# First full version of an adaLN block with chunked test-time-training attention and a top-2 MoE, written in raw Bass with hand-built semaphore queues

A Trainium2 kernel in raw Bass, reviewed for correctness before it was run.

## The reference

~~~python
import numpy as np
import jax
import jax.numpy as jnp
def _softmax(x, axis=-1):
    return jax.nn.softmax(x, axis=axis)
def _gelu(x):
    return jax.nn.gelu(x, approximate=True)
def _silu(x):
    return jax.nn.silu(x)
def _sigmoid(x):
    return jax.nn.sigmoid(x)
def _layernorm(x, axis=-1, eps=1e-05):
    m = jnp.mean(x, axis=axis, keepdims=True)
    v = jnp.var(x, axis=axis, keepdims=True)
    return (x - m) / jnp.sqrt(v + eps)
def _scatter_add(tgt, idx, src, axis=0):
    return tgt.at[idx].add(src)
def _segment_sum(src, seg, n):
    return jax.ops.segment_sum(src, seg, n)
kernel_name = 'mk_adaln_d1_jaxref_r4_089881'
def setup_inputs(seed: int=0):
    np.random.seed(seed)
    _w = jnp.asarray
    def _L0_attn_setup():
        import jax, jax.numpy as jnp
        import numpy as np
        B, L, DIM = (2, 1024, 512)
        HEAD_DIM = 128
        H = DIM // HEAD_DIM
        CHUNK = 128
        NS_STEPS = 2
        BASE_LR_INV = float(np.log(np.expm1(0.01)))
        def silu(x):
            return x * jax.nn.sigmoid(x)
        def silu_backprop(dy, x):
            s = jax.nn.sigmoid(x)
            return dy * s * (1.0 + x * (1.0 - s))
        def newtonschulz5(G, steps=NS_STEPS):
            a, b, c = (3.4445, -4.775, 2.0315)
            X = G.astype(jnp.bfloat16)
            X = X / (jnp.linalg.norm(X, axis=(1, 2), keepdims=True) + 1e-07)
            for _ in range(steps):
                A = X @ X.transpose(0, 2, 1)
                Bm = b * A + c * (A @ A)
                X = a * X + Bm @ X
            return X
        key = jax.random.key(seed)
        ks = jax.random.split(key, 8)
        gain = np.sqrt(2.0)
        x = jax.random.normal(ks[0], (B, L, DIM), jnp.float32)
        w0 = jax.random.normal(ks[1], (H, HEAD_DIM, HEAD_DIM), jnp.float32) * (gain / np.sqrt(HEAD_DIM))
        w1 = jax.random.normal(ks[2], (H, HEAD_DIM, HEAD_DIM), jnp.float32) * (gain / np.sqrt(HEAD_DIM))
        w2 = jax.random.normal(ks[3], (H, HEAD_DIM, HEAD_DIM), jnp.float32) * (gain / np.sqrt(HEAD_DIM))
        W_qkv = jax.random.normal(ks[4], (DIM, 3 * DIM), jnp.float32) / np.sqrt(DIM)
        W_lr = jax.random.normal(ks[5], (DIM, 3 * H), jnp.float32) / np.sqrt(DIM)
        b_lr = jnp.zeros((3 * H,), jnp.float32)
        W_proj = jax.random.normal(ks[6], (DIM, DIM), jnp.float32) / np.sqrt(DIM)
        onorm_w = jnp.ones((HEAD_DIM,), jnp.float32)
        return {'x': x, 'w0': w0, 'w1': w1, 'w2': w2, 'W_qkv': W_qkv, 'W_lr': W_lr, 'b_lr': b_lr, 'W_proj': W_proj, 'onorm_w': onorm_w}
    _L0_attn_in = _L0_attn_setup()
    def _L0_ffn_setup():
        import jax, jax.numpy as jnp
        import numpy as np
        TOP_K = 2
        SCALING = 2.0
        key = jax.random.key(seed)
        ks = jax.random.split(key, 10)
        B, S, H, I, E, R = (1, 128, 512, 256, 8, 16)
        w = 1.0 / np.sqrt(H)
        inp = {'x': jax.random.normal(ks[0], (B, S, H), jnp.float32), 'gate_weight': jax.random.normal(ks[1], (E, H), jnp.float32) * w, 'gate_lora_A': jax.random.normal(ks[2], (R, H), jnp.float32) * 0.02, 'gate_lora_B': jax.random.normal(ks[3], (E, R), jnp.float32) * 0.02, 'gate_up_proj': jax.random.normal(ks[4], (E, H, 2 * I), jnp.float32) * w, 'down_proj': jax.random.normal(ks[5], (E, I, H), jnp.float32) * (1.0 / np.sqrt(I)), 'gup_lora_A': jax.random.normal(ks[6], (E, R, H), jnp.float32) * 0.02, 'gup_lora_B': jax.random.normal(ks[7], (E, 2 * I, R), jnp.float32) * 0.02, 'down_lora_A': jax.random.normal(ks[8], (E, R, I), jnp.float32) * 0.02, 'down_lora_B': jax.random.normal(ks[9], (E, H, R), jnp.float32) * 0.02}
        return inp
    _L0_ffn_in = _L0_ffn_setup()
    _L0_c = _w((lambda *s: np.random.randn(*s).astype(np.float32) * 0.05)(1, 512))
    _L0_wmod = _w((lambda *s: np.random.randn(*s).astype(np.float32) * 0.05)(512, 6 * 512) * 512 ** (-0.5))
    _d = {'L0_attn_x': _L0_attn_in['x'], 'L0_attn_w0': _L0_attn_in['w0'], 'L0_attn_w1': _L0_attn_in['w1'], 'L0_attn_w2': _L0_attn_in['w2'], 'L0_attn_W_qkv': _L0_attn_in['W_qkv'], 'L0_attn_W_lr': _L0_attn_in['W_lr'], 'L0_attn_b_lr': _L0_attn_in['b_lr'], 'L0_attn_W_proj': _L0_attn_in['W_proj'], 'L0_attn_onorm_w': _L0_attn_in['onorm_w'], 'L0_ffn_gate_weight': _L0_ffn_in['gate_weight'], 'L0_ffn_gate_lora_A': _L0_ffn_in['gate_lora_A'], 'L0_ffn_gate_lora_B': _L0_ffn_in['gate_lora_B'], 'L0_ffn_gate_up_proj': _L0_ffn_in['gate_up_proj'], 'L0_ffn_down_proj': _L0_ffn_in['down_proj'], 'L0_ffn_gup_lora_A': _L0_ffn_in['gup_lora_A'], 'L0_ffn_gup_lora_B': _L0_ffn_in['gup_lora_B'], 'L0_ffn_down_lora_A': _L0_ffn_in['down_lora_A'], 'L0_ffn_down_lora_B': _L0_ffn_in['down_lora_B'], 'L0_c': _L0_c, 'L0_wmod': _L0_wmod}
    _x0 = _d['L0_attn_x']
    _d['L0_attn_x'] = jax.random.normal(jax.random.fold_in(jax.random.key(seed), 1), (1, 2048, 512), dtype=_x0.dtype)
    del _x0
    return _d
def reference(L0_attn_x, L0_attn_w0, L0_attn_w1, L0_attn_w2, L0_attn_W_qkv, L0_attn_W_lr, L0_attn_b_lr, L0_attn_W_proj, L0_attn_onorm_w, L0_ffn_gate_weight, L0_ffn_gate_lora_A, L0_ffn_gate_lora_B, L0_ffn_gate_up_proj, L0_ffn_down_proj, L0_ffn_gup_lora_A, L0_ffn_gup_lora_B, L0_ffn_down_lora_A, L0_ffn_down_lora_B, L0_c, L0_wmod):
    def _L0_attn_ref(x, w0, w1, w2, W_qkv, W_lr, b_lr, W_proj, onorm_w):
        import jax, jax.numpy as jnp
        import numpy as np
        B, L, DIM = (2, 1024, 512)
        HEAD_DIM = 128
        H = DIM // HEAD_DIM
        CHUNK = 128
        NS_STEPS = 2
        BASE_LR_INV = float(np.log(np.expm1(0.01)))
        def silu(x):
            return x * jax.nn.sigmoid(x)
        def silu_backprop(dy, x):
            s = jax.nn.sigmoid(x)
            return dy * s * (1.0 + x * (1.0 - s))
        def newtonschulz5(G, steps=NS_STEPS):
            a, b, c = (3.4445, -4.775, 2.0315)
            X = G.astype(jnp.bfloat16)
            X = X / (jnp.linalg.norm(X, axis=(1, 2), keepdims=True) + 1e-07)
            for _ in range(steps):
                A = X @ X.transpose(0, 2, 1)
                Bm = b * A + c * (A @ A)
                X = a * X + Bm @ X
            return X
        b, l, d = x.shape
        bh = b * H
        qkv = silu(x @ W_qkv)
        qkv = qkv.reshape(b, l, 3, H, HEAD_DIM).transpose(2, 0, 3, 1, 4).reshape(3, bh, l, HEAD_DIM)
        q, k, v = (qkv[0], qkv[1], qkv[2])
        q = q / (jnp.linalg.norm(q, axis=2, keepdims=True) + 1e-05)
        k = k / (jnp.linalg.norm(k, axis=2, keepdims=True) + 1e-05)
        lr = jax.nn.softplus(x @ W_lr + b_lr + BASE_LR_INV)
        lr = lr.reshape(b, l, 3, H, 1).transpose(2, 0, 3, 1, 4).reshape(3, bh, l, 1)
        lr0, lr1, lr2 = (lr[0], lr[1], lr[2])
        w0b = jnp.tile(w0, (b, 1, 1))
        w1b = jnp.tile(w1, (b, 1, 1))
        w2b = jnp.tile(w2, (b, 1, 1))
        w0n = jnp.linalg.norm(jax.lax.stop_gradient(w0b), axis=1, keepdims=True)
        w1n = jnp.linalg.norm(jax.lax.stop_gradient(w1b), axis=1, keepdims=True)
        w2n = jnp.linalg.norm(jax.lax.stop_gradient(w2b), axis=1, keepdims=True)
        nC = l // CHUNK
        def resh(t):
            return t.reshape(bh, nC, CHUNK, t.shape[-1]).transpose(1, 0, 2, 3)
        qc, kc, vc, l0c, l1c, l2c = map(resh, (q, k, v, lr0, lr1, lr2))
        def step(carry, inp):
            w0_, w1_, w2_ = carry
            qi, ki, vi, lr0i, lr1i, lr2i = inp
            gate = ki @ w0_
            hb = ki @ w2_
            sg = silu(gate)
            hidden = sg * hb
            dhidden = vi @ w1_.transpose(0, 2, 1)
            dhbm = dhidden * sg
            dgate = dhidden * hb
            dgba = silu_backprop(dgate, gate)
            w1g = newtonschulz5(jnp.einsum('bch,bcd->bhd', hidden * lr1i, vi))
            w0g = newtonschulz5(jnp.einsum('bcd,bch->bdh', ki * lr0i, dgba))
            w2g = newtonschulz5(jnp.einsum('bcd,bch->bdh', ki * lr2i, dhbm))
            w1_ = w1_ + w1g
            w0_ = w0_ + w0g
            w2_ = w2_ + w2g
            w0_ = w0_ / (jnp.linalg.norm(w0_, axis=1, keepdims=True) + 1e-05) * w0n
            w1_ = w1_ / (jnp.linalg.norm(w1_, axis=1, keepdims=True) + 1e-05) * w1n
            w2_ = w2_ / (jnp.linalg.norm(w2_, axis=1, keepdims=True) + 1e-05) * w2n
            oi = silu(qi @ w0_) * (qi @ w2_) @ w1_
            return ((w0_, w1_, w2_), oi)
        (_, _, _), out = jax.lax.scan(step, (w0b, w1b, w2b), (qc, kc, vc, l0c, l1c, l2c))
        out = out.transpose(1, 0, 2, 3).reshape(bh, l, HEAD_DIM)
        out = out * jax.lax.rsqrt(jnp.mean(out * out, axis=-1, keepdims=True) + 1e-05) * onorm_w
        out = out.reshape(b, H, l, HEAD_DIM).transpose(0, 2, 1, 3).reshape(b, l, d)
        return out @ W_proj
    def _L0_ffn_ref(x, gate_weight, gate_lora_A, gate_lora_B, gate_up_proj, down_proj, gup_lora_A, gup_lora_B, down_lora_A, down_lora_B):
        import jax, jax.numpy as jnp
        import numpy as np
        TOP_K = 2
        SCALING = 2.0
        B, S, H = x.shape
        xf = x.reshape(-1, H)
        gate_delta = SCALING * (gate_lora_B @ gate_lora_A)
        router_logits = xf @ gate_weight.T + xf @ gate_delta.T
        probs = jax.nn.softmax(router_logits.astype(jnp.float32), axis=-1)
        routing_weights, selected = jax.lax.top_k(probs, TOP_K)
        routing_weights = routing_weights / routing_weights.sum(-1, keepdims=True)
        routing_weights = routing_weights.astype(xf.dtype)
        gup = jnp.einsum('th,eho->teo', xf, gate_up_proj)
        gup = gup + SCALING * jnp.einsum('ter,eor->teo', jnp.einsum('th,erh->ter', xf, gup_lora_A), gup_lora_B)
        gates, h = jnp.split(gup, 2, axis=-1)
        h = jax.nn.silu(gates) * h
        out = jnp.einsum('tei,eih->teh', h, down_proj)
        out = out + SCALING * jnp.einsum('ter,ehr->teh', jnp.einsum('tei,eri->ter', h, down_lora_A), down_lora_B)
        out_sel = jnp.take_along_axis(out, selected[:, :, None], axis=1)
        y = jnp.einsum('tkh,tk->th', out_sel, routing_weights)
        return y.reshape(B, S, H)
    x = L0_attn_x
    mod = (_silu(L0_c) @ L0_wmod).reshape(L0_c.shape[0], 6, 1, -1)
    sa, ca, ga, sb, cb, gb = (mod[:, 0], mod[:, 1], mod[:, 2], mod[:, 3], mod[:, 4], mod[:, 5])
    ga = (2 * (ga >= 0) - 1) * jnp.maximum(jnp.abs(ga), 0.25)
    gb = (2 * (gb >= 0) - 1) * jnp.maximum(jnp.abs(gb), 0.25)
    h = _layernorm(x, axis=-1) * (1 + ca) + sa
    x = x + ga * _L0_attn_ref(h, L0_attn_w0, L0_attn_w1, L0_attn_w2, L0_attn_W_qkv, L0_attn_W_lr, L0_attn_b_lr, L0_attn_W_proj, L0_attn_onorm_w)
    h = _layernorm(x, axis=-1) * (1 + cb) + sb
    x = x + gb * _L0_ffn_ref(h, L0_ffn_gate_weight, L0_ffn_gate_lora_A, L0_ffn_gate_lora_B, L0_ffn_gate_up_proj, L0_ffn_down_proj, L0_ffn_gup_lora_A, L0_ffn_gup_lora_B, L0_ffn_down_lora_A, L0_ffn_down_lora_B)
    return x
_drawn_inputs = setup_inputs
def setup_inputs(seed=0):
    import zlib
    import numpy as np
    out = dict(_drawn_inputs(seed))
    spreads = {'L0_attn_b_lr': (0.0, 2.0), 'L0_attn_onorm_w': (1.0, 0.2)}
    factors = {'L0_ffn_gate_lora_A': 2.85,
     'L0_ffn_gate_lora_B': 2.835,
     'L0_ffn_gup_lora_A': 5.094,
     'L0_ffn_gup_lora_B': 5.049,
     'L0_ffn_down_lora_A': 8.0,
     'L0_ffn_down_lora_B': 8.0}
    for name, (base, spread) in spreads.items():
        noise = np.random.default_rng([zlib.crc32(name.encode()), seed]).standard_normal(out[name].shape)
        drawn = base * np.exp(spread * noise) if base else spread * noise
        out[name] = jnp.asarray(drawn.astype(out[name].dtype))
    for name, factor in factors.items():
        out[name] = (out[name] * factor).astype(out[name].dtype)
    return out
~~~

## The kernel

A first version; none has passed the check yet.

The kernel computes the whole block on one core: modulation, layer norm, fast-weight attention with two Newton–Schulz steps per chunk, projection, router and eight experts with LoRA folded into the weights. Each operation is recorded in a per-engine queue with the tokens it must wait for, and every operation raises its engine's semaphore by one. `apply_` of the previous chunk and `prep` of the next are interleaved into `ttt`, while PSUM banks rotate through a free list. Newton–Schulz runs on an unnormalised bf16 matrix, with the norm and the powers of `NSC` folded into later scalings.

~~~python
from contextlib import ExitStack
import numpy as np
import concourse.bass as bass
from concourse import mybir
F32 = mybir.dt.float32
BF16 = mybir.dt.bfloat16
U32 = mybir.dt.uint32
ALU = mybir.AluOpType
ACT = mybir.ActivationFunctionType
AX = mybir.AxisListType.X
NC = 16
H = 4
NE = 8
LNEPS = 1e-5
NSA, NSB, NSC = 3.4375, -4.78125, 2.03125
LRBASE = float(np.log(np.expm1(0.01)))
class Engine:
    def __init__(self, sem):
        self.sem, self.queue, self.count = sem, [], 0
    def play(self, eng):
        seen = {}
        for waits, issue, inc in self.queue:
            for sem, value in waits:
                if seen.get(id(sem), 0) < value:
                    eng.wait_ge(sem, value)
                    seen[id(sem)] = value
            ins = issue(eng)
            if inc is not None:
                ins.then_inc(*inc)
def adaln_block(nc, A, out, h2_dram):
    ctx = ExitStack()
    with ctx:
        def sb(name, shape, dt=F32):
            return ctx.enter_context(nc.sbuf_tensor("t_" + name, shape, dt))
        def sem(name):
            return ctx.enter_context(nc.semaphore(name))
        PE, DVE, SCA, POOL, SP = [Engine(sem("e_" + n)) for n in ("pe", "dve", "act", "pool", "sp")]
        def op(e, issue, *after):
            e.count += 1
            e.queue.append(([w for w in after if w is not None], issue, (e.sem, 1)))
            return (e.sem, e.count)
        dsems = {}
        def dma(e, name, dst, src, *after):
            if name not in dsems:
                dsems[name] = [sem("d_" + name), 0]
            s = dsems[name]
            waits = [w for w in after if w is not None]
            if s[1]:
                waits.append((s[0], s[1]))
            s[1] += 16
            e.queue.append((waits, lambda g: g.dma_start(dst, src), (s[0], 16)))
            return (s[0], s[1])
        wqkv = sb("wqkv", [128, 4, 1536])
        wproj = sb("wproj", [128, 4, 512])
        x1 = sb("x1", [128, NC, 512])
        ca_b, sa_b, cb_b, sb_b = [sb(n, [128, 512]) for n in ("ca_b", "sa_b", "cb_b", "sb_b")]
        ident = sb("ident", [128, 128])
        identb = sb("identb", [128, 128], BF16)
        ones = sb("ones", [128, 128])
        half = sb("half", [128, 16])
        mhalf = sb("mhalf", [128, 16])
        wlr = sb("wlr", [128, 4, 12])
        blr = sb("blr", [128, 12])
        gwm = sb("gwm", [128, 4, NE])
        gwlA = sb("gwlA", [16, 512])
        gwlB = sb("gwlB", [16, NE])
        onw = sb("onw", [128, 1])
        wn = sb("wn", [128, 3, H])
        route = sb("route", [128, NC, NE])
        iota8 = sb("iota8", [128, NE])
        W = [sb(f"W{i}", [128, 512]) for i in range(3)]
        WT = [sb(f"WT{i}", [128, 512]) for i in range(3)]
        NT = 27648
        arena = sb("arena", [128, NT])
        small = sb("small", [128, 1024])
        banks = [ctx.enter_context(nc.psum_tensor(f"bank{i}", [128, 512], F32)) for i in range(8)]
        block = ctx.enter_context(nc.Block())
        pos = [0]
        def at(n):
            o = pos[0]
            pos[0] += n
            assert pos[0] <= NT, pos[0]
            return arena[:, o:o + n]
        spos = [0]
        def sm(n):
            o = spos[0]
            spos[0] += n
            assert spos[0] <= 1024
            return small[:, o:o + n]
        def h4(ap):
            return ap.rearrange("p (h d) -> p h d", h=H)
        def bc(ap, n=128):
            return ap.unsqueeze(2).to_broadcast([ap.shape[0], ap.shape[1], n])
        free = [(i, None) for i in range(8)]
        def take():
            i, t = free.pop(0)
            return i, banks[i], t
        def give(i, t):
            free.append((i, t))
        def products(dst, pairs, after, start=True, stop=True):
            def issue(g):
                for n, (o, l, r) in enumerate(pairs):
                    m = g.matmul(o, l, r, start=True, stop=True)
                return m
            return op(PE, issue, *after)
        def heads(bank, lhs, rhs, *after):
            c = [slice(128 * h, 128 * h + 128) for h in range(H)]
            return products(bank, [(bank[:, s], lhs[:, s], rhs[:, s]) for s in c], after)
        def summed(dst, pairs, *after):
            def issue(g):
                for n, (l, r) in enumerate(pairs):
                    m = g.matmul(dst, l, r, start=(n == 0), stop=(n == len(pairs) - 1))
                return m
            return op(PE, issue, *after)
        def turned(bank, src, n, idn, *after):
            def issue(g):
                for k in range(n):
                    m = g.transpose(bank[:, 128 * k:128 * k + 128], src[:, 128 * k:128 * k + 128], idn)
                return m
            return op(PE, issue, *after)
        def act(dst, src, f, *after, scale=1.0, bias=0.0):
            return op(SCA, lambda g: g.activation(dst, src, f, scale=scale, bias=bias), *after)
        def acopy(dst, src, *after):
            return op(SCA, lambda g: g.copy(dst, src), *after)
        def tt(e, dst, a, b, o, *after):
            return op(e, lambda g: g.tensor_tensor(dst, a, b, o), *after)
        def ts(e, dst, a, s1, s2, o0, o1, *after):
            return op(e, lambda g: g.tensor_scalar(dst, a, s1, s2, o0, o1) if s2 is not None
                      else g.tensor_scalar(dst, a, s1, None, o0), *after)
        def stt(dst, a, s, b, o0, o1, *after):
            return op(DVE, lambda g: g.scalar_tensor_tensor(out=dst, in0=a, scalar=s, in1=b, op0=o0, op1=o1), *after)
        def rsum(dst, src, *after):
            return op(DVE, lambda g: g.tensor_reduce(dst, src, AX, ALU.add), *after)
        def recip(dst, src, *after):
            return op(DVE, lambda g: g.reciprocal(dst, src), *after)
        t_m0 = op(POOL, lambda g: g.memset(ident[:, :], 0.0))
        t_id = op(POOL, lambda g: g.affine_select(out=ident[:, :], in_=ident[:, :], compare_op=ALU.not_equal,
                                                  fill=1.0, base=0, pattern=[[-1, 128]], channel_multiplier=1), t_m0)
        t_half = op(POOL, lambda g: g.memset(half[:, :], 0.5))
        t_mhalf = op(POOL, lambda g: g.memset(mhalf[:, :], -0.5))
        t_io = None
        for j in range(NE):
            t_io = op(POOL, lambda g, j=j: g.memset(iota8[:, j:j + 1], float(j)))
        t_ones = op(DVE, lambda g: g.memset(ones[:, :], 1.0))
        t_idb = op(DVE, lambda g: g.tensor_copy(identb[:, :], ident[:, :]), t_id)
        base = pos[0]
        ccol = sm(4)
        tcol = sm(4)
        wm = [at(2048) for _ in range(6)]
        cbc = at(512)
        d_c = dma(SP, "c", ccol, A["c"])
        wmod_v = A["wmod"].rearrange("(k p) n -> p k n", p=128)
        ORDER = [1, 0, 2, 4, 3, 5]
        d_wm = {}
        def wmod_load(i):
            d_wm[i] = dma(SP, f"wm{i}", wm[i].rearrange("p (k n) -> p k n", k=4), wmod_v[:, :, 512 * i:512 * i + 512])
        for i in ORDER[:2]:
            wmod_load(i)
        d_x = []
        for c in range(NC):
            if c < 2:
                d_x.append(dma(SCA, f"x{c % 4}", x1[:, c, :], A["x"][128 * c:128 * c + 128, :]))
        d_w = []
        for i in range(3):
            d_w.append(dma(SCA, f"w{i}", h4(W[i][:, :]), A[f"w{i}"].rearrange("h p n -> p h n")))
        d_lr = dma(SCA, "wlr", wlr[:, :, :], A["W_lr"].rearrange("(k p) n -> p k n", p=128))
        d_blr = dma(SCA, "blr", blr[:, :], A["b_lr"].partition_broadcast(128) if False else A["b_lr"].to_broadcast([128, 12]))
        d_on = dma(SCA, "onw", onw[:, :], A["onorm"])
        wq_v = A["W_qkv"].rearrange("(k p) n -> p k n", p=128)
        d_wq = [dma(SP, f"wq{k}", wqkv[:, k, :], wq_v[:, k, :]) for k in range(4)]
        d_gA = dma(SCA, "gwlA", gwlA[:, :], A["gate_lora_A"])
        d_gB = dma(SCA, "gwlB", gwlB[:, :], A["gate_lora_BT"])
        d_gw = dma(SCA, "gwm", gwm[:, :, :], A["gate_wT"].rearrange("(k p) n -> p k n", p=128))
        for i in ORDER[2:3]:
            wmod_load(i)
        d_wp = dma(SP, "wproj", wproj[:, :, :], A["W_proj"].rearrange("(k p) n -> p k n", p=128))
        for i in ORDER[3:]:
            wmod_load(i)
        for c in range(2, NC):
            d_x.append(dma(SP, f"x{c % 4}", x1[:, c, :], A["x"][128 * c:128 * c + 128, :]))
        t = act(tcol, ccol, ACT.Tanh, d_c, scale=0.5)
        t = stt(tcol, tcol, 1.0, ccol, ALU.add, ALU.mult, t)
        t = ts(DVE, tcol, tcol, 0.5, None, ALU.mult, None, t)
        for k in range(4):
            t_cb = ts(DVE, cbc[:, 128 * k:128 * k + 128], ones[:, :], tcol[:, k:k + 1], None, ALU.mult, None, t, t_ones)
        def mod_row(i):
            b, bank, fr = take()
            v = wm[i].rearrange("p (k n) -> p k n", k=4)
            t = summed(bank[:, :], [(cbc[:, 128 * k:128 * k + 128], v[:, k, :]) for k in range(4)], t_cb, d_wm[i], fr)
            return b, bank, t
        b, bank, t = mod_row(1)
        t_ca = ts(DVE, ca_b[:, :], bank[:, :], 1.0, None, ALU.add, None, t)
        give(b, t_ca)
        b, bank, t = mod_row(0)
        t_sa = acopy(sa_b[:, :], bank[:, :], t)
        give(b, t_sa)
        sq3 = [at(512) for _ in range(3)]
        nrm = [sm(4) for _ in range(3)]
        t_W, t_WT = [None] * 3, [None] * 3
        for i in range(3):
            b, bank, fr = take()
            t = turned(bank, W[i], 4, ident[:, :], d_w[i], t_id, fr)
            t_WT[i] = acopy(WT[i][:, :], bank[:, :], t)
            give(b, t_WT[i])
            t = act(sq3[i], WT[i][:, :], ACT.Square, t_WT[i])
            t = rsum(nrm[i], h4(sq3[i]), t)
            t_wn = tt(POOL, wn[:, i, :], nrm[i], half[:, 0:4], ALU.pow, t, t_half)
            t_W[i] = d_w[i]
        hA = at(512)
        hT = [at(512) for _ in range(2)]
        th = [at(512) for _ in range(3)]
        raw = [at(512) for _ in range(3)]
        sqp = at(1024)
        kl0, kl2, vl, qT, kT, vT = [[at(512) for _ in range(2)] for _ in range(6)]
        after_mod = pos[0]
        pos[0] = base
        Bf = [at(512) for _ in range(8)]
        tg, hb, sg2, hid, dgt, npp, dgb, dhm = Bf
        def bfa():
            return at(256).bitcast(BF16)
        NX, NXT, NA, NTT, NZ, NZT = [[bfa() for _ in range(3)] for _ in range(6)]
        z2, zz = [bfa() for _ in range(3)], [at(512) for _ in range(2)]
        ap_t, ap_a, ap_s, osb = [at(512) for _ in range(4)]
        assert pos[0] <= base + 6 * 2048 + 512
        pos[0] = after_mod
        oT, h2, h2T = [at(512) for _ in range(3)]
        bst = sm(6)
        mv, rstd = [sm(2) for _ in range(2)], [sm(1) for _ in range(2)]
        z12, na12, e12, p12, s12, lr12 = [sm(12) for _ in range(5)] + [[sm(12) for _ in range(2)]]
        q12 = sm(12)
        n8, r8 = sm(8), sm(8)
        nss, nsn, nsr, nsr2 = [[sm(4) for _ in range(3)] for _ in range(4)]
        wss, wsc = [[sm(4) for _ in range(3)] for _ in range(2)]
        oss, orr = sm(4), sm(4)
        mv2, bst2, rst2 = sm(2), sm(6), sm(1)
        lg, ex8, mx8, e1, oh1, oh2, nmx, rsm, k8 = [sm(8) for _ in range(9)]
        gx = [sm(8) for _ in range(4)]
        R = {}
        def rd(name):
            return R.get(name)
        def prep(c):
            b2 = c % 2
            t = op(DVE, lambda g: g.bn_stats(bst, x1[:, c, :]), d_x[c])
            t = op(DVE, lambda g: g.bn_aggr(mv[b2], bst), t)
            t = ts(DVE, rstd[b2], mv[b2][:, 1:2], LNEPS, None, ALU.add, None, t)
            t = tt(POOL, rstd[b2], rstd[b2], mhalf[:, 0:1], ALU.pow, t, t_mhalf)
            t = ts(POOL, hA, x1[:, c, :], mv[b2][:, 0:1], rstd[b2], ALU.subtract, ALU.mult, t, rd("hA"))
            t = tt(POOL, hA, hA, ca_b[:, :], ALU.mult, t, t_ca)
            t_h = tt(POOL, hA, hA, sa_b[:, :], ALU.add, t, t_sa)
            b, bank, fr = take()
            t = turned(bank, hA, 4, ident[:, :], t_h, fr)
            R["hA"] = t
            t_hT = acopy(hT[b2], bank[:, :], t, rd(("hT", b2)))
            give(b, t_hT)
            yield
            hk = [hT[b2][:, 128 * k:128 * k + 128] for k in range(4)]
            t_raw = []
            for j in (1, 2, 0):
                b, bank, fr = take()
                t = summed(bank[:, :], [(hk[k], wqkv[:, k, 512 * j:512 * j + 512]) for k in range(4)], t_hT, fr, *d_wq)
                ta = act(th[j], bank[:, :], ACT.Tanh, t, rd(("th", j)), scale=0.5)
                t = stt(raw[j], th[j], 1.0, bank[:, :], ALU.add, ALU.mult, ta, rd(("raw", j)))
                R["th", j] = t
                give(b, t)
                t_raw.append(t)
                yield
            t_k, t_v, t_q = t_raw
            b, bank, fr = take()
            t = summed(bank[:, 0:12], [(hk[k], wlr[:, k, :]) for k in range(4)], t_hT, fr, d_lr)
            R["hT", b2] = t
            t = tt(DVE, z12, bank[:, 0:12], blr[:, :], ALU.add, t, t_blr)
            give(b, t)
            t = stt(na12, z12, -1.0, z12, ALU.mult, ALU.min, t)
            te = act(e12, na12, ACT.Exp, t)
            t = ts(DVE, s12, e12, 2.0, None, ALU.add, None, te)
            t = recip(s12, s12, t)
            t = tt(DVE, s12, s12, e12, ALU.mult, t)
            t = tt(DVE, q12, s12, s12, ALU.mult, t)
            t = ts(DVE, p12, q12, 1.0 / 15, None, ALU.mult, None, t)
            for n in (13, 11, 9, 7, 5, 3):
                t = stt(p12, p12, 1.0 / n, q12, ALU.add, ALU.mult, t)
            t = stt(p12, p12, 1.0, s12, ALU.add, ALU.mult, t)
            t2 = ts(DVE, z12, z12, 0.0, None, ALU.max, None, t)
            L = lr12[b2]
            t_lr = stt(L, p12, 2.0, z12, ALU.mult, ALU.add, t2)
            yield
            tq = tt(POOL, sqp[:, 0:512], raw[0], raw[0], ALU.mult, t_q)
            tk = tt(POOL, sqp[:, 512:1024], raw[1], raw[1], ALU.mult, t_k)
            t = rsum(n8, sqp.rearrange("p (h d) -> p h d", h=8), tq, tk)
            t = tt(POOL, n8, n8, half[:, 0:8], ALU.pow, t)
            t = ts(DVE, n8, n8, 2e-5, None, ALU.add, None, t)
            t = recip(r8, n8, t)
            tk = tt(DVE, h4(raw[1]), h4(raw[1]), bc(r8[:, 4:8]), ALU.mult, t)
            tq = tt(DVE, h4(raw[0]), h4(raw[0]), bc(r8[:, 0:4]), ALU.mult, t)
            yield
            out_t = {}
            for name, src, dst, ts_ in (("kT", raw[1], kT, tk), ("vT", raw[2], vT, t_v), ("qT", raw[0], qT, tq)):
                b, bank, fr = take()
                t = turned(bank, src, 4, ident[:, :], ts_, fr)
                R["raw", {"kT": 1, "vT": 2, "qT": 0}[name]] = t
                ta = acopy(dst[b2], bank[:, :], t, rd((name, b2)))
                give(b, ta)
                out_t[name] = ta
            yield
            ta = tt(POOL, h4(vl[b2]), h4(raw[2]), bc(L[:, 4:8]), ALU.mult, t_lr, t_v, rd(("vl", b2)))
            tb = tt(POOL, h4(kl0[b2]), h4(raw[1]), bc(L[:, 0:4]), ALU.mult, t_lr, tk, rd(("kl0", b2)))
            tc = tt(POOL, h4(kl2[b2]), h4(raw[1]), bc(L[:, 8:12]), ALU.mult, t_lr, tk, rd(("kl2", b2)))
            out_t["vl"], out_t["kl0"], out_t["kl2"] = ta, tb, tc
            R["rawp"] = tc
            out_t["q"] = tc
            PREP[c] = out_t
        PREP = {}
        def ttt(c):
            P, b2 = PREP[c], c % 2
            b, gbank, fr = take()
            t_g = heads(gbank, kT[b2], W[0], P["kT"], t_W[0], fr)
            bh_, hbank, fr = take()
            t_hb = heads(hbank, kT[b2], W[2], t_W[2], fr)
            R["kT", b2] = t_hb
            bd, dbank, fr = take()
            t_d = heads(dbank, vT[b2], WT[1], P["vT"], t_WT[1], fr)
            R["vT", b2] = t_d
            t_tg = act(tg, gbank[:, :], ACT.Tanh, t_g, scale=0.5)
            t_hbs = acopy(hb, hbank[:, :], t_hb)
            give(bh_, t_hbs)
            t_sg = stt(sg2, tg, 1.0, gbank[:, :], ALU.add, ALU.mult, t_tg)
            give(b, t_sg)
            t_hid = tt(POOL, hid, sg2, hb, ALU.mult, t_sg, t_hbs)
            t_dhm = tt(DVE, dhm, dbank[:, :], sg2, ALU.mult, t_d, t_sg)
            t_dg = tt(DVE, dgt, dbank[:, :], hb, ALU.mult, t_hbs)
            give(bd, t_dg)
            yield
            t = stt(npp, tg, -1.0, sg2, ALU.add, ALU.mult, t_sg)
            t = stt(npp, tg, 2.0, npp, ALU.mult, ALU.subtract, t)
            t_dgb = stt(dgb, npp, 2.0, dgt, ALU.add, ALU.mult, t, t_dg)
            src = {1: (hid, vl[b2], t_hid, P["vl"], 4e-7), 2: (kl2[b2], dhm, P["kl2"], t_dhm, 4e-7),
                   0: (kl0[b2], dgb, P["kl0"], t_dgb, 8e-7)}
            order = (1, 2, 0)
            t_x, t_r, t_xt, t_a, t_t, t_z, t_zt, t_z2 = [{} for _ in range(8)]
            for i in order:
                l, r, w1_, w2_, eps = src[i]
                b, bank, fr = take()
                t = heads(bank, l, r, w1_, w2_, fr)
                R[{1: ("vl", b2), 2: ("kl2", b2), 0: ("kl0", b2)}[i]] = t
                t_x[i] = acopy(NX[i], bank[:, :], t)
                give(b, t_x[i])
            yield
            for i in order:
                eps = src[i][4]
                b, bank, fr = take()
                bb = bank[:, 0:256].bitcast(BF16)
                t = turned(bb, NX[i], 4, identb[:, :], t_x[i], t_idb, fr)
                t_xt[i] = acopy(NXT[i], bb, t)
                give(b, t_xt[i])
                t = tt(POOL, sq3[i], NX[i], NX[i], ALU.mult, t_x[i])
                t = rsum(nss[i], h4(sq3[i]), t)
                b, bank, fr = take()
                t = summed(bank[:, 0:4], [(ones[:, :], nss[i])], t, fr)
                t = op(DVE, lambda g, i=i, bank=bank: g.tensor_copy(nsn[i], bank[:, 0:4]), t)
                give(b, t)
                t = tt(POOL, nsn[i], nsn[i], half[:, 0:4], ALU.pow, t)
                t = ts(DVE, nsn[i], nsn[i], eps, None, ALU.add, None, t)
                t = recip(nsr[i], nsn[i], t)
                t_r[i] = tt(DVE, nsr2[i], nsr[i], nsr[i], ALU.mult, t)
                yield
            def gram(i, xt, t_in):
                b, bank, fr = take()
                t = heads(bank, xt, xt, t_in, fr)
                t_a[i] = tt(DVE, h4(NA[i]), h4(bank[:, :]), bc(nsr2[i]), ALU.mult, t, t_r[i])
                give(b, t_a[i])
            def poly(i, s):
                b, bank, fr = take()
                t = heads(bank, NA[i], NA[i], t_a[i], fr)
                t_t[i] = stt(NTT[i], NA[i], s, bank[:, :], ALU.mult, ALU.add, t)
                give(b, t_t[i])
            for i in order:
                gram(i, NXT[i], t_xt[i])
            yield
            for i in order:
                poly(i, NSB / NSC)
            yield
            for i in order:
                b, bank, fr = take()
                t = heads(bank, NX[i], NTT[i], t_t[i], fr)
                t_zt[i] = stt(NZT[i], NXT[i], NSA / NSC, bank[:, :], ALU.mult, ALU.add, t)
                give(b, t_zt[i])
                b, bank, fr = take()
                t = heads(bank, NTT[i], NX[i], fr)
                t_z[i] = stt(NZ[i], NX[i], NSA / NSC, bank[:, :], ALU.mult, ALU.add, t)
                give(b, t_z[i])
            yield
            for i in order:
                gram(i, NZT[i], t_zt[i])
            yield
            for i in order:
                poly(i, NSB / NSC ** 3)
            yield
            t_n = {}
            for n, i in enumerate(order):
                b, bank, fr = take()
                t = heads(bank, NZ[i], NTT[i], t_t[i], t_z[i], fr)
                t = stt(z2[i], NZT[i], NSA / NSC ** 5, bank[:, :], ALU.mult, ALU.add, t)
                give(b, t)
                t = tt(POOL, h4(zz[n % 2]), h4(z2[i]), bc(nsr[i]), ALU.mult, t, rd(("zz", n % 2)))
                t = stt(WT[i][:, :], zz[n % 2], NSC ** 6, WT[i][:, :], ALU.mult, ALU.add, t, t_WT[i])
                R["zz", n % 2] = t
                t_n[i] = t
                ta = act(sq3[i], WT[i][:, :], ACT.Square, t)
                t = rsum(wss[i], h4(sq3[i]), ta)
                t = tt(POOL, wss[i], wss[i], half[:, 0:4], ALU.pow, t)
                t_n[i] = t
            yield
            for i in order:
                t = ts(DVE, wss[i], wss[i], 1e-5, None, ALU.add, None, t_n[i])
                t = recip(wsc[i], wss[i], t)
                t = tt(DVE, wsc[i], wsc[i], wn[:, i, :], ALU.mult, t, t_wn)
                t_WT[i] = tt(DVE, h4(WT[i][:, :]), h4(WT[i][:, :]), bc(wsc[i]), ALU.mult, t)
                b, bank, fr = take()
                t = turned(bank, WT[i], 4, ident[:, :], t_WT[i], fr)
                t_W[i] = acopy(W[i][:, :], bank[:, :], t, rd(("W", i)))
                give(b, t_W[i])
            yield
        def apply_(c):
            P, b2 = PREP[c], c % 2
            b, bank, fr = take()
            tg_ = heads(bank, W[0], qT[b2], P["qT"], t_W[0], fr)
            R["W", 0] = tg_
            ta = act(ap_t, bank[:, :], ACT.Tanh, tg_, scale=0.5)
            t = stt(ap_a, ap_t, 1.0, bank[:, :], ALU.add, ALU.mult, ta)
            give(b, t)
            b, bank, fr = take()
            th_ = heads(bank, W[2], qT[b2], t_W[2], fr)
            R["W", 2] = th_
            R["qT", b2] = th_
            t = tt(DVE, ap_s, ap_a, bank[:, :], ALU.mult, th_, t)
            give(b, t)
            yield
            b, bank, fr = take()
            t = heads(bank, ap_s, W[1], t, t_W[1], fr)
            R["W", 1] = t
            ta = act(ap_t, bank[:, :], ACT.Square, t)
            t = rsum(oss, h4(ap_t), ta)
            t = ts(DVE, oss, oss, 0.25 / 128, LNEPS, ALU.mult, ALU.add, t)
            t = tt(POOL, orr, oss, mhalf[:, 0:4], ALU.pow, t)
            t = tt(DVE, h4(osb), h4(bank[:, :]), bc(orr), ALU.mult, t)
            give(b, t)
            yield
            b, bank, fr = take()
            t = turned(bank, osb, 4, ident[:, :], t, fr)
            t = acopy(oT, bank[:, :], t)
            give(b, t)
            b, bank, fr = take()
            t = summed(bank[:, :], [(oT[:, 128 * k:128 * k + 128], wproj[:, k, :]) for k in range(4)], t, t_wp, fr)
            t_x1 = tt(DVE, x1[:, c, :], x1[:, c, :], bank[:, :], ALU.add, t)
            give(b, t_x1)
            yield
            t = op(DVE, lambda g: g.bn_stats(bst2, x1[:, c, :]), t_x1)
            t = op(DVE, lambda g: g.bn_aggr(mv2, bst2), t)
            t = ts(DVE, rst2, mv2[:, 1:2], LNEPS, None, ALU.add, None, t)
            t = tt(POOL, rst2, rst2, mhalf[:, 0:1], ALU.pow, t)
            t = ts(POOL, h2, x1[:, c, :], mv2[:, 0:1], rst2, ALU.subtract, ALU.mult, t)
            t = tt(POOL, h2, h2, cb_b[:, :], ALU.mult, t, t_cbm)
            t = tt(POOL, h2, h2, sb_b[:, :], ALU.add, t, t_sbm)
            b, bank, fr = take()
            t = turned(bank, h2, 4, ident[:, :], t, fr)
            t_h2 = acopy(h2T, bank[:, :], t, rd("h2T"))
            give(b, t_h2)
            R["h2T"] = dma(SP, "h2s", h2_dram[c], h2T, t_h2)
            yield
            b, bank, fr = take()
            t = summed(bank[:, 0:NE], [(h2T[:, 128 * k:128 * k + 128], gwm[:, k, :]) for k in range(4)], t_h2, t_gw, fr)
            tl = op(DVE, lambda g: g.tensor_copy(lg, bank[:, 0:NE]), t)
            give(b, tl)
            t = op(DVE, lambda g: g.max(mx8, lg), tl)
            t = ts(DVE, nmx[:, 0:1], mx8[:, 0:1], -1.0, None, ALU.mult, None, t)
            t = act(ex8, lg, ACT.Exp, t, bias=nmx[:, 0:1])
            t = op(DVE, lambda g: g.max(mx8, ex8), t)
            t = op(DVE, lambda g: g.max_index(k8.bitcast(U32), mx8, ex8), t)
            t = op(DVE, lambda g: g.tensor_copy(e1, k8.bitcast(U32)), t)
            ta = ts(DVE, oh1, iota8[:, :], e1[:, 0:1], mx8[:, 0:1], ALU.is_equal, ALU.mult, t, t_io)
            tb = ts(DVE, oh2, iota8[:, :], e1[:, 1:2], mx8[:, 1:2], ALU.is_equal, ALU.mult, ta)
            t = tt(DVE, oh1, oh1, oh2, ALU.add, tb)
            t = tt(DVE, rsm[:, 0:1], mx8[:, 0:1], mx8[:, 1:2], ALU.add, t)
            t = recip(rsm[:, 1:2], rsm[:, 0:1], t)
            t = ts(DVE, route[:, c, :], oh1, rsm[:, 1:2], None, ALU.mult, None, t)
            R["route"] = t
            yield
        t_blr = ts(DVE, blr[:, :], blr[:, :], LRBASE, None, ALU.add, None, d_blr)
        for _ in prep(0):
            pass
        for row, dst in ((4, cb_b), (3, sb_b)):
            b, bank, t = mod_row(row)
            if row == 4:
                t_cbm = ts(DVE, dst[:, :], bank[:, :], 1.0, None, ALU.add, None, t)
                give(b, t_cbm)
            else:
                t_sbm = acopy(dst[:, :], bank[:, :], t)
                give(b, t_sbm)
        gab = [sb("gab", [128, 512]), sb("gbb", [128, 512])]
        tmpg = sq3[0]
        def gate_row(row, dst, factor):
            b, bank, t = mod_row(row)
            t1 = ts(DVE, dst, bank[:, :], 0.0, 2.0, ALU.is_ge, ALU.mult, t)
            t2 = ts(DVE, tmpg, bank[:, :], -1.0, None, ALU.mult, None, t1)
            t2 = tt(DVE, tmpg, bank[:, :], tmpg, ALU.max, t2)
            give(b, t2)
            t2 = ts(DVE, tmpg, tmpg, 0.25, factor, ALU.max, ALU.mult, t2)
            return stt(dst, dst, -1.0, tmpg, ALU.add, ALU.mult, t2)
        t_ga = gate_row(2, gab[0][:, :], 0.5)
        t_gb = gate_row(5, gab[1][:, :], 0.5)
        for k in range(4):
            t_wp = stt(wproj[:, k, :], wproj[:, k, :], onw[:, 0:1], gab[0][:, :], ALU.mult, ALU.mult, t_ga, d_wp, d_on)
        for k in range(4):
            b, bank, fr = take()
            t = summed(bank[:, 0:NE], [(gwlA[:, 128 * k:128 * k + 128], gwlB[:, :])], d_gA, d_gB, fr)
            t_gw = stt(gwm[:, k, :], bank[:, 0:NE], 2.0, gwm[:, k, :], ALU.mult, ALU.add, t, d_gw)
            give(b, t_gw)
        def all_of(*gs):
            for g in gs:
                yield from g
        for c in range(NC + 1):
            fill = all_of(*([apply_(c - 1)] if c >= 1 else []), *([prep(c + 1)] if c + 1 < NC else []))
            if c < NC:
                for n, _ in enumerate(ttt(c)):
                    if n:
                        next(fill, None)
                        if n % 2:
                            next(fill, None)
            for _ in fill:
                pass
        pos[0] = 0
        endp = [(e.sem, e.count) for e in (PE, DVE, SCA, POOL)] + [R["h2T"]]
        h2T_all = wqkv[:, :, :].rearrange("p k n -> p (k n)"), wproj[:, :, :].rearrange("p k n -> p (k n)")
        def h2t(c):
            return h2T_all[0][:, 512 * c:512 * c + 512] if c < 12 else h2T_all[1][:, 512 * (c - 12):512 * (c - 12) + 512]
        d_h = []
        for c in range(NC):
            d_h.append(dma(SP, f"h{c}", h2t(c), h2_dram[c], *endp))
        gup = [at(2048) for _ in range(2)]
        dwn = [at(1024) for _ in range(2)]
        lga, lgb, lda, ldb = [[at(512) for _ in range(2)] for _ in range(4)]
        ft, fa, fs, fT = [[at(256) for _ in range(2)] for _ in range(4)]
        R2 = {}
        last_x = [None] * NC
        step = 0
        for e in range(NE):
            s = e % 2
            w = [R2.get(("w", s))] + endp
            dg_ = dma(SP, f"fg{s}", gup[s].rearrange("p (k n) -> p k n", k=4),
                      A["gate_up"][e].rearrange("(k p) n -> p k n", p=128), *w)
            dd_ = dma(SP, f"fd{s}", dwn[s].rearrange("p (k n) -> p k n", k=2),
                      A["down"][e].rearrange("(k p) n -> p k n", p=128), *w)
            dl = [dma(SCA, f"fl{n}{s}", dst[s][0:16, 0:m], A[src][e], *w) for n, (dst, m, src) in enumerate(
                ((lga, 512, "gup_lora_A"), (lgb, 512, "gup_lora_BT"), (lda, 256, "down_lora_A"), (ldb, 512, "down_lora_BT")))]
            tm = None
            for k in range(4):
                b, bank, fr = take()
                t = summed(bank[:, :], [(lga[s][0:16, 128 * k:128 * k + 128], lgb[s][0:16, :])], fr, dl[0], dl[1])
                g_ = gup[s][:, 512 * k:512 * k + 512]
                tm = stt(g_, bank[:, :], 2.0, g_, ALU.mult, ALU.add, t, dg_)
                give(b, tm)
            for k in range(2):
                b, bank, fr = take()
                t = summed(bank[:, :], [(lda[s][0:16, 128 * k:128 * k + 128], ldb[s][0:16, :])], fr, dl[2], dl[3])
                g_ = dwn[s][:, 512 * k:512 * k + 512]
                tm = stt(g_, bank[:, :], 2.0, g_, ALU.mult, ALU.add, t, dd_)
                give(b, tm)
                tm = tt(DVE, g_, g_, gab[1][:, :], ALU.mult, tm)
            R2["w", s] = t
            for c in range(NC):
                u = step % 2
                step += 1
                b, bank, fr = take()
                hc = h2t(c)
                t = summed(bank[:, :], [(hc[:, 128 * k:128 * k + 128], gup[s][:, 512 * k:512 * k + 512]) for k in range(4)],
                           tm, fr, d_h[c])
                ta = act(ft[u], bank[:, 0:256], ACT.Tanh, t, rd(("ft", u)), scale=0.5)
                t = stt(fa[u], ft[u], 1.0, bank[:, 0:256], ALU.add, ALU.mult, ta)
                R["ft", u] = t
                t = stt(fs[u], fa[u], route[:, c, e:e + 1], bank[:, 256:512], ALU.mult, ALU.mult, t, rd(("fs", u)))
                give(b, t)
                b, bank, fr = take()
                t = turned(bank, fs[u], 2, ident[:, :], t, fr)
                R["fs", u] = t
                t = acopy(fT[u], bank[:, 0:256], t, rd(("fT", u)))
                give(b, t)
                b, bank, fr = take()
                t = summed(bank[:, :], [(fT[u][:, 128 * k:128 * k + 128], dwn[s][:, 512 * k:512 * k + 512]) for k in range(2)],
                           t, fr)
                R["fT", u] = t
                R2["w", s] = t
                t = tt(DVE, x1[:, c, :], x1[:, c, :], bank[:, :], ALU.add, t, last_x[c])
                give(b, t)
                last_x[c] = t
        d_out = [dma(SP, f"o{c % 4}", out[128 * c:128 * c + 128, :], x1[:, c, :], last_x[c]) for c in range(NC)]
        for d in d_out:
            SP.queue.append(([d], lambda g: g.nop(), None))
        @block.tensor
        def _(g):
            PE.play(g)
        @block.vector
        def _(g):
            DVE.play(g)
        @block.scalar
        def _(g):
            SCA.play(g)
        @block.gpsimd
        def _(g):
            POOL.play(g)
        @block.sync
        def _(g):
            SP.play(g)
def kernel(**inputs):
    import numpy as _np
    import concourse.bacc as _bacc
    from concourse import mybir as _mybir
    from concourse.bass_utils import run_bass_kernel_spmd as _run
    g = {k: _np.asarray(v) for k, v in inputs.items()}
    a = {
        "x": g["L0_attn_x"].reshape(2048, 512),
        "w0": g["L0_attn_w0"], "w1": g["L0_attn_w1"], "w2": g["L0_attn_w2"],
        "W_qkv": g["L0_attn_W_qkv"], "W_lr": g["L0_attn_W_lr"], "b_lr": g["L0_attn_b_lr"].reshape(1, 12),
        "W_proj": g["L0_attn_W_proj"], "onorm": g["L0_attn_onorm_w"].reshape(128, 1),
        "gate_wT": g["L0_ffn_gate_weight"].T, "gate_lora_A": g["L0_ffn_gate_lora_A"],
        "gate_lora_BT": g["L0_ffn_gate_lora_B"].T,
        "gate_up": g["L0_ffn_gate_up_proj"], "down": g["L0_ffn_down_proj"],
        "gup_lora_A": g["L0_ffn_gup_lora_A"], "gup_lora_BT": g["L0_ffn_gup_lora_B"].transpose(0, 2, 1),
        "down_lora_A": g["L0_ffn_down_lora_A"], "down_lora_BT": g["L0_ffn_down_lora_B"].transpose(0, 2, 1),
        "c": g["L0_c"].reshape(4, 128).T, "wmod": g["L0_wmod"],
    }
    nc = _bacc.Bacc("TRN2", target_bir_lowering=False, num_devices=1)
    arrays, A = {}, {}
    for name, v in a.items():
        v = _np.ascontiguousarray(v)
        arrays["in_" + name] = v
        A[name] = nc.dram_tensor("in_" + name, v.shape, _mybir.dt.from_np(v.dtype), kind="ExternalInput").ap()
    out = nc.dram_tensor("out_x", (2048, 512), _mybir.dt.float32, kind="ExternalOutput").ap()
    h2d = nc.dram_tensor("h2_scratch", (NC, 128, 512), _mybir.dt.float32, kind="Internal").ap()
    adaln_block(nc, A, out, h2d)
    r = _run(nc, [arrays], core_ids=[0])
    return r.results[0]["out_x"].reshape(1, 2048, 512)
~~~

## The check

The check is the build for the chip, then a run in the instruction-level simulator with its race detector on. The run must end, and the outputs must be finite and agree with the reference within bounds. The ways it can end:

A. it passes
B. a data race: two accesses to the same memory (SBUF, PSUM or DRAM) that nothing orders, a PSUM bank conflict among them
C. a semaphore race: a wait that different increments can meet, or an increment or clear that is not ordered with a wait and can change what the wait sees
D. deadlock or hang: instructions wait on each other for ever, whether the build finds the cycle, the simulator stops, or the run times out
E. NaN or inf turns up in an output or on the way
F. wrong values: finite, but they differ from the reference by more than the check allows
G. a read of memory that was never written or still holds another tile's data, or an access out of bounds
H. the build refuses the kernel: no space, an operand or instruction that the hardware rules do not allow, or a check of the builder such as low-precision accumulation
I. the chip stops the program with an error

## The review, before the run

**Deadlock.** Every token passed in `after` was issued earlier in one global trace order, and each queue keeps that order, so no wait cycle can form. All banks are given back before any `yield`. At most three of eight are held at once, so `free.pop(0)` never meets an empty list.

**Semaphores.** Engine semaphores are raised only by their own engine. A DMA semaphore that is used again first waits for its earlier total (`waits.append((s[0], s[1]))`). That covers `x0` and `x1`, which move from the scalar queue to SP. There are 5 engine and 58 DMA semaphores. The DVE count ends near 2,200.

**PSUM.** Banks read by two engines are chained:
- `gbank` goes to Tanh, then to `stt(sg2…, t_tg)`.
- The output bank in `apply_` goes to Square, `rsum`, then `osb`.
- The FFN bank goes to `ft`, `fa`, `fs`.

The token given back is always the last reader. Heads share a bank with `start=True` each, but nothing accumulates across heads. POOL never takes a PSUM operand.

**Arena reuse.** `Bf`, `NX`…`NZT`, `z2`, `zz`, `ap_*` and `osb` lie over `wm` and `cbc`. The last reads of those are PE `mod_row` matmuls. Every first overwrite follows a later PE token, directly or through SCA or DVE. The total is 26112 + 1536 = 27648, exactly `NT`. FFN buffers end at 12288, and their DMAs wait on `endp`, which includes the last `h2s` store.

**Least trusted place: `raw`.** `R["rawp"] = tc` is stored but never read, so the next `stt(raw[j]…)` names only the PE transpose as an earlier reader. POOL also reads `raw[1]` and `raw[2]` for `kl0`, `kl2` and `vl`. The next `prep` runs its `hA` steps on POOL after those reads, with waits on POOL's own later count. PE, SCA, PE, SCA and then DVE follow from `t_h`, so the overwrite is ordered.

**Other reuse.**
- `W[i]` is overwritten only after `rd(("W", i))`. Both W-reading steps of `apply_(c-1)` are traced at n = 1, before the last segment of `ttt(c)`.
- `kT`, `vT`, `qT`, `vl` and `kl*` are double-buffered and guarded by tokens from two chunks earlier.
- `h2T` waits for its store, and PE order covers its matmul reader.
- `mv2` and `rst2` are rewritten after DVE has waited on the router matmul, which follows POOL's `h2`.
- `sq3` alternates between POOL and SCA, with a DVE `rsum` chained between.
- Expert weights wait on `R2["w", s]`, the last PE read from expert e−2.

**Late binding.** Lambdas run at `play`. `bank` in the router copy is the last assignment in that generator; the `nsn` copy binds `bank=bank`. `c` and `b2` are per generator.

**Space.** Tensors add up to about 209,300 bytes per partition. The Trainium skill's SBUF page gives about 208 KiB usable, so it fits with about 3.5 KiB spare.

**Mathematics.**
- `dgb` is (2 + 2t + s − t·s)·dgate, four times the true derivative. The doubled `v` makes the gradient scales 4, 4 and 8, matching eps 4e-7, 4e-7 and 8e-7.
- The second step gives Bm/c⁵ from `NSB / NSC ** 3`. `z2` is X₂ᵀ·n/c⁶, undone by `NSC ** 6` and `nsr`.
- 3.4375, −4.78125 and 2.03125 are the bf16 roundings of the reference constants.
- The softplus series has ratio at most 1/3 and runs to the fifteenth power.
- The factors 0.25/128 and 0.5 absorb the doubled silu. Row order sa, ca, ga, sb, cb, gb matches.

**Numerics.** The reference rounds its Frobenius norm to bf16 and this code does not, a scale difference of about 0.2% per update. Column renormalisation limits the drift. A few router choices may flip, with small effect.

**Uninitialised reads.** None found: `max` gets eight columns, LoRA tiles are read only on rows 0:16, and partial banks are read only where written.

**Remaining doubt.** Builder acceptance of `ALU.pow` on POOL, the positional `tensor_reduce` arguments, and `gab` allocated inside the open block cannot be closed from the code alone.

A 0.64, B 0.09, C 0.02, D 0.03, E 0.02, F 0.07, G 0.02, H 0.10, I 0.01

Forecast: A

## The result

The version gave wrong values.

~~~text
output 0 (1, 2048, 512): relative error 3.091e-02 (under 2e-2 is asked for); farthest at (0, 678, 221): -7.10037899017334 for 1.0067750215530396
~~~

## The repair

A later version passed the same check. Against the failing version:

~~~diff
--- before.py
+++ after.py
@@ -219,7 +219,7 @@
         def bfa():
             return at(256).bitcast(BF16)
         NX, NXT, NA, NTT, NZ, NZT = [[bfa() for _ in range(3)] for _ in range(6)]
-        z2, zz = [bfa() for _ in range(3)], [at(512) for _ in range(2)]
+        XH = [bfa() for _ in range(3)]
         ap_t, ap_a, ap_s, osb = [at(512) for _ in range(4)]
         assert pos[0] <= base + 6 * 2048 + 512
         pos[0] = after_mod
@@ -229,7 +229,8 @@
         z12, na12, e12, p12, s12, lr12 = [sm(12) for _ in range(5)] + [[sm(12) for _ in range(2)]]
         q12 = sm(12)
         n8, r8 = sm(8), sm(8)
-        nss, nsn, nsr, nsr2 = [[sm(4) for _ in range(3)] for _ in range(4)]
+        nss, nsr = [[sm(4) for _ in range(3)] for _ in range(2)]
+        nb0, nb1, nb2 = [[sm(2).bitcast(BF16) for _ in range(3)] for _ in range(3)]
         wss, wsc = [[sm(4) for _ in range(3)] for _ in range(2)]
         oss, orr = sm(4), sm(4)
         mv2, bst2, rst2 = sm(2), sm(6), sm(1)
@@ -342,73 +343,61 @@
                 b, bank, fr = take()
                 t = heads(bank, l, r, w1_, w2_, fr)
                 R[{1: ("vl", b2), 2: ("kl2", b2), 0: ("kl0", b2)}[i]] = t
-                t_x[i] = acopy(NX[i], bank[:, :], t)
+                t_x[i] = acopy(XH[i], bank[:, :], t)
                 give(b, t_x[i])
+                t = tt(POOL, sq3[i], XH[i], XH[i], ALU.mult, t_x[i])
+                t_r[i] = rsum(nss[i], h4(sq3[i]), t)
             yield
             for i in order:
                 eps = src[i][4]
                 b, bank, fr = take()
-                bb = bank[:, 0:256].bitcast(BF16)
-                t = turned(bb, NX[i], 4, identb[:, :], t_x[i], t_idb, fr)
-                t_xt[i] = acopy(NXT[i], bb, t)
-                give(b, t_xt[i])
-                t = tt(POOL, sq3[i], NX[i], NX[i], ALU.mult, t_x[i])
-                t = rsum(nss[i], h4(sq3[i]), t)
-                b, bank, fr = take()
-                t = summed(bank[:, 0:4], [(ones[:, :], nss[i])], t, fr)
-                t = op(DVE, lambda g, i=i, bank=bank: g.tensor_copy(nsn[i], bank[:, 0:4]), t)
+                t = summed(bank[:, 0:4], [(ones[:, :], nss[i])], t_r[i], fr)
+                t = op(DVE, lambda g, i=i, bank=bank: g.tensor_copy(nb0[i], bank[:, 0:4]), t)
                 give(b, t)
-                t = tt(POOL, nsn[i], nsn[i], half[:, 0:4], ALU.pow, t)
-                t = ts(DVE, nsn[i], nsn[i], eps, None, ALU.add, None, t)
-                t = recip(nsr[i], nsn[i], t)
-                t_r[i] = tt(DVE, nsr2[i], nsr[i], nsr[i], ALU.mult, t)
+                t = tt(POOL, nb1[i], nb0[i], half[:, 0:4], ALU.pow, t)
+                t = ts(DVE, nb2[i], nb1[i], eps, None, ALU.add, None, t)
+                t = recip(nsr[i], nb2[i], t)
+                t_x[i] = tt(DVE, h4(NX[i]), h4(XH[i]), bc(nsr[i]), ALU.mult, t)
+            yield
+            for it in range(2):
+                for i in order:
+                    b, bank, fr = take()
+                    bb = bank[:, 0:256].bitcast(BF16)
+                    t = turned(bb, NX[i], 4, identb[:, :], t_x[i], t_idb, fr)
+                    t_xt[i] = acopy(NXT[i], bb, t)
+                    give(b, t_xt[i])
                 yield
-            def gram(i, xt, t_in):
-                b, bank, fr = take()
-                t = heads(bank, xt, xt, t_in, fr)
-                t_a[i] = tt(DVE, h4(NA[i]), h4(bank[:, :]), bc(nsr2[i]), ALU.mult, t, t_r[i])
-                give(b, t_a[i])
-            def poly(i, s):
-                b, bank, fr = take()
-                t = heads(bank, NA[i], NA[i], t_a[i], fr)
-                t_t[i] = stt(NTT[i], NA[i], s, bank[:, :], ALU.mult, ALU.add, t)
-                give(b, t_t[i])
+                for i in order:
+                    b, bank, fr = take()
+                    t = heads(bank, NXT[i], NXT[i], t_xt[i], fr)
+                    t_a[i] = acopy(NA[i], bank[:, :], t)
+                    give(b, t_a[i])
+                    last = (NX, NXT)[it]
+                    t_z[i] = ts(DVE, NZ[i], last[i], NSA, None, ALU.mult, None, (t_x, t_xt)[it][i])
+                yield
+                for i in order:
+                    b, bank, fr = take()
+                    t = heads(bank, NA[i], NA[i], t_a[i], fr)
+                    t_t[i] = acopy(NTT[i], bank[:, :], t)
+                    give(b, t_t[i])
+                    ta = ts(DVE, NA[i], NA[i], NSB, None, ALU.mult, None, t_a[i], t)
+                    tb = ts(DVE, NTT[i], NTT[i], NSC, None, ALU.mult, None, t_t[i])
+                    t_t[i] = tt(DVE, NTT[i], NTT[i], NA[i], ALU.add, tb, ta)
+                yield
+                for i in order:
+                    b, bank, fr = take()
+                    l, r = (NTT[i], NX[i]) if it == 0 else (NX[i], NTT[i])
+                    t = heads(bank, l, r, t_t[i], fr)
+                    t = acopy(NZT[i], bank[:, :], t)
+                    give(b, t)
+                    t_x[i] = tt(DVE, NX[i] if it == 0 else NZT[i], NZT[i], NZ[i], ALU.add, t, t_z[i])
+                yield
+            t_n = {}
             for i in order:
-                gram(i, NXT[i], t_xt[i])
-            yield
-            for i in order:
-                poly(i, NSB / NSC)
-            yield
-            for i in order:
-                b, bank, fr = take()
-                t = heads(bank, NX[i], NTT[i], t_t[i], fr)
-                t_zt[i] = stt(NZT[i], NXT[i], NSA / NSC, bank[:, :], ALU.mult, ALU.add, t)
-                give(b, t_zt[i])
-                b, bank, fr = take()
-                t = heads(bank, NTT[i], NX[i], fr)
-                t_z[i] = stt(NZ[i], NX[i], NSA / NSC, bank[:, :], ALU.mult, ALU.add, t)
-                give(b, t_z[i])
-            yield
-            for i in order:
-                gram(i, NZT[i], t_zt[i])
-            yield
-            for i in order:
-                poly(i, NSB / NSC ** 3)
-            yield
-            t_n = {}
-            for n, i in enumerate(order):
-                b, bank, fr = take()
-                t = heads(bank, NZ[i], NTT[i], t_t[i], t_z[i], fr)
-                t = stt(z2[i], NZT[i], NSA / NSC ** 5, bank[:, :], ALU.mult, ALU.add, t)
-                give(b, t)
-                t = tt(POOL, h4(zz[n % 2]), h4(z2[i]), bc(nsr[i]), ALU.mult, t, rd(("zz", n % 2)))
-                t = stt(WT[i][:, :], zz[n % 2], NSC ** 6, WT[i][:, :], ALU.mult, ALU.add, t, t_WT[i])
-                R["zz", n % 2] = t
-                t_n[i] = t
+                t = tt(POOL, WT[i][:, :], NZT[i], WT[i][:, :], ALU.add, t_x[i], t_WT[i])
                 ta = act(sq3[i], WT[i][:, :], ACT.Square, t)
                 t = rsum(wss[i], h4(sq3[i]), ta)
-                t = tt(POOL, wss[i], wss[i], half[:, 0:4], ALU.pow, t)
-                t_n[i] = t
+                t_n[i] = tt(POOL, wss[i], wss[i], half[:, 0:4], ALU.pow, t)
             yield
             for i in order:
                 t = ts(DVE, wss[i], wss[i], 1e-5, None, ALU.add, None, t_n[i])
~~~

## Why

The algebra of the failing Newton–Schulz section is right. Its rounding is not the reference's.

The reference casts G to bf16 and stays there. It rounds the norm and the divided X. Each step then rounds eight results: A, b·A, A@A, c·(A@A), their sum, a·X, Bm@X, and the final sum. The failing version rounds differently:
- `NX` holds the unnormalised matrix, so X = G/n is never rounded. The norm `nsn` stays fp32 and enters as `nsr2` after each Gram product and as `nsr` at the end.
- `t_t[i] = stt(NTT[i], NA[i], s, bank[:, :], ALU.mult, ALU.add, t)` makes the whole polynomial with one rounding, where the reference has four.
- `NZ`, `NZT` and `z2` are each one `stt` from PSUM, so one rounding replaces three.
- The stored values carry factors such as 1/c and 1/c⁵. With c = 2.03125 these are not powers of two, so even the roundings that remain fall elsewhere.

That is three roundings per step against eight, plus a norm that can differ by about 0.2–0.3%. The version may be nearer the exact mathematics, but it is farther from the reference. The result enters `WT`, which is carried through 16 chunks.

The message suggests how this small difference became 3.091e-02. One element is -7.10 against 1.007, a gap of 8.1. A smooth error of under one per cent would hardly move one element that far. A token sent to another expert can.

An estimate from the input scales:
- `gb` is floored at 0.25, and the enlarged LoRA factors make one expert add about 2.5 rms per element.
- Output rms is then about 2. Swapping near-tied second and third experts changes a row by about 1.3 rms.
- If the relative error is a norm ratio, four or five swapped rows of 2048 give about 3e-2, and two already reach 2e-2.
- With logits near 1.15 rms, an error of 0.1–0.2% in the router input swaps about that many rows. Attention is about a quarter of `x1`, so an error of about 0.4–0.8% in attention is enough, a size that bf16 rounding differences can produce.

The repair follows the reference's roundings closely, though it sums unrounded squares and multiplies by a reciprocal in place of the division:
- `nb0`, `nb1` and `nb2` hold the sum of squares, its root and root plus eps in bf16.
- `t_x[i] = tt(DVE, h4(NX[i]), h4(XH[i]), bc(nsr[i]), ALU.mult, t)` rounds the normalised X before any product.
- In the `for it in range(2)` loop, `NA`, `NZ`, `NTT`, the scaled `NA`, the scaled `NTT`, their sum, `NZT` and the last sum are the same eight roundings. The second trip works on the transpose, which rounds each element alike.

This cures the disagreement, since the reference defines the answer. It does not make the iteration more exact. The whole diff belongs to this rewrite. `XH` in place of `z2` and `zz`, the earlier square sums and the `WT` add on POOL are housekeeping that adds no needed rounding.

Not settled: which rounding mattered most, since all were replaced together; whether row 678 really changed expert; and the repaired version's error, which is not printed.

## On a chip

A disagreement of the same kind should appear on a chip, because it lies in where the code rounds to bf16 and not in any ordering. The Trainium skill's pages on VectorE and ScalarE say both engines compute internally in fp32, so a fused `stt` rounds to bf16 only when it writes its result. No chip run is shown.

## The review in hindsight

The review met part of the cause and dismissed it: "The reference rounds its Frobenius norm to bf16 and this code does not, a scale difference of about 0.2% per update. Column renormalisation limits the drift. A few router choices may flip, with small effect." F got only 0.07.

Two things went unchecked. First, it named one missing rounding and did not count the rest. `poly` is one `stt` where the reference has `b * A + c * (A @ A)` in bf16, and `NX` is never divided before the products. The mathematics paragraph proved `z2` equal to X₂ᵀ·n/c⁶, which is equality in exact arithmetic only.

Second, "small effect" had no number. The factors in `setup_inputs` (5.094, 5.049, 8.0, 8.0) make an expert's output about 10 rms, or 2.5 after the 0.25 gate. A swapped row then has a relative error near 0.65, and about two such rows spend the 2e-2 allowance if the error is a norm ratio. The size of a swapped row was available from the reference alone; the 2e-2 bound is printed only with the result.

Its checks on ordering and space agree with the result, and the builder doubts it left open did not come true: the only complaint was about values.

## What to carry to other kernels

When a reference iterates in bf16, list every result it rounds and set the kernel's own rounding points beside them. Folding scales that are not powers of two, or fusing steps, keeps the algebra but changes the numbers. If a top-k choice follows, work out how many changed rows the error bound allows before calling the drift harmless. Being nearer the exact mathematics does not mean agreeing with a low-precision reference.
